# A change to a kernel

A Trainium2 kernel in raw Bass. Each change is traced through the code before it is run; then its result is given, and at the end why.

## The inputs

From the reference program:

~~~python
kernel_name = 'mk_cond_resid_d2_seqx_r2_b44e0b'
_drawn_inputs = setup_inputs
def setup_inputs(seed: int=0):
    np.random.seed(seed)
    _w = jnp.asarray
    def _rec_inputs():
        import jax
        import jax.numpy as jnp
        _rk = jax.random.key(seed)
        x = -0.000125 + 0.9999 * jax.random.normal(jax.random.fold_in(_rk, 1), (8, 512, 2048), jnp.float32)
        _lenS = 512 - jax.random.randint(jax.random.fold_in(_rk, 7), (8,), 0, max(1, 512 // 4) + 1, jnp.int32)
        _lenS2 = 512 - jax.random.randint(jax.random.fold_in(_rk, 8), (8,), 0, max(1, 512 // 4) + 1, jnp.int32)
        itok_B_3_7 = jax.random.randint(jax.random.fold_in(_rk, 11), (8,), 3, 8, jnp.int32)
        itok_B_0_15 = jax.random.randint(jax.random.fold_in(_rk, 12), (8,), 0, 16, jnp.int32)
        return (x, itok_B_3_7, itok_B_0_15)
    x, itok_B_3_7, itok_B_0_15 = _rec_inputs()
    def _L0_cond_setup():
        import jax, jax.numpy as jnp
        import numpy as np
        RANK = 16
        ALPHA = 16.0
        SCALING = ALPHA / RANK
        N_ADAPTERS = 8
        IN_F = 2048
        OUT_F = 2048
        BATCH = 4
        SEQ = 1024
        key = jax.random.key(seed)
        kx, ka, kb, ki = jax.random.split(key, 4)
        x = jax.random.normal(kx, (BATCH, SEQ, IN_F), dtype=jnp.float32)
        A = jax.random.normal(ka, (N_ADAPTERS, OUT_F, RANK), dtype=jnp.float32) * 0.02
        B = jax.random.normal(kb, (N_ADAPTERS, RANK, IN_F), dtype=jnp.float32) * 0.02
        adapter_ids = jax.random.randint(ki, (BATCH,), 0, N_ADAPTERS, dtype=jnp.int32)
        return {'x': x, 'A': A, 'B': B, 'adapter_ids': adapter_ids}
    _L0_cond_all = _L0_cond_setup()
    _L0_cond_in = {k: v for k, v in _L0_cond_all.items() if k in ('A', 'B')}
    del _L0_cond_all
    def _L1_cond_setup():
        import jax, jax.numpy as jnp
        import numpy as np
        SCALING = 16.0 / 16
        key = jax.random.key(seed)
        k1, k2, k3, k4, k5 = jax.random.split(key, 5)
        B, S, D_IN, D_OUT, R, N_ADPT = (8, 1024, 2048, 2048, 16, 16)
        x = jax.random.normal(k1, (B, S, D_IN), dtype=jnp.float32)
        adapter_indices = jax.random.randint(k2, (B,), 0, N_ADPT, dtype=jnp.int32)
        W = jax.random.normal(k3, (D_IN, D_OUT), dtype=jnp.float32) * 0.02
        lora_A = jax.random.normal(k4, (N_ADPT, D_IN, R), dtype=jnp.float32) * 0.02
        lora_B = jax.random.normal(k5, (N_ADPT, R, D_OUT), dtype=jnp.float32) * 0.02
        return {'x': x, 'adapter_indices': adapter_indices, 'W': W, 'lora_A': lora_A, 'lora_B': lora_B}
    _L1_cond_all = _L1_cond_setup()
    _L1_cond_in = {k: v for k, v in _L1_cond_all.items() if k in ('W', 'lora_A', 'lora_B')}
    del _L1_cond_all
    return {'x': x, 'itok_B_3_7': itok_B_3_7, 'itok_B_0_15': itok_B_0_15, 'L0_cond_A': _L0_cond_in['A'], 'L0_cond_B': _L0_cond_in['B'], 'L1_cond_W': _L1_cond_in['W'], 'L1_cond_lora_A': _L1_cond_in['lora_A'], 'L1_cond_lora_B': _L1_cond_in['lora_B']}
def setup_inputs(seed=0):
    import zlib
    import numpy as np
    out = dict(_drawn_inputs(seed))
    spreads = {}
    factors = {}
    for name, (base, spread) in spreads.items():
        noise = np.random.default_rng([zlib.crc32(name.encode()), seed]).standard_normal(out[name].shape)
        drawn = base * np.exp(spread * noise) if base else spread * noise
        out[name] = jnp.asarray(drawn.astype(out[name].dtype))
    for name, factor in factors.items():
        out[name] = (out[name] * factor).astype(out[name].dtype)
    return out
~~~

## The kernel

This version passes the check below. Parts that the changes do not touch are left out, as marked.

~~~python
from contextlib import ExitStack
import concourse.bass as bass
from concourse import mybir
F32 = mybir.dt.float32
F32R = mybir.dt.float32r
I32 = mybir.dt.int32
ALU = mybir.AluOpType
P = 128
P1, P2, P6, P7, P4, P3, P5 = range(7)
PRODUCTS, UNITS = 7, 8
X11, X12, X21, X22 = range(4)
S2, S3 = range(2)
A11, A12, A21, A22 = range(4)
P_PRODUCTS = (P1, P2, P7, P4)
def lora_residual_program(nc, xT, ids0, ids1, A0n, B0, W, A1, B1, yT):
    NB = ids0.shape[1]
    NA0, _, C, R = A0n.shape
    NA1 = B1.shape[0]
    N = xT.shape[3]
    D = C * P
    HC = C // 2
    HD = D // 2
    PAIRS = NB // 2
    LAST = PAIRS * PRODUCTS * UNITS
    BANKS, RAWS, STAGES = 5, 4, 4
    def at(n):
        return n // (PRODUCTS * UNITS), n // UNITS % PRODUCTS, n % UNITS
    def unit(p, o, u):
        return (p * PRODUCTS + o) * UNITS + u
# ... lines 30 to 33 left out
    raw_of, raw_plan = {}, []
    for n in range(LAST):
        p, o, u = at(n)
        raw_of[n] = len(raw_plan)
        raw_plan.append(n)
        if two_blocks(p, o) or (p, o) == (0, P1):
            raw_plan.append(n)
    def main_raw(n):
# ... lines 42 to 53 stand in the diff
    for p in range(PAIRS):
        stage_plan += [("fix", p, q) for q in range(2 * UNITS)] if p == 1 else []
        for kind, half in (("c11", 0), ("c21", 1)):
# ... lines 57 to 68 stand in the diff
    lr_load_at = {use[3] - (2 if i == 4 else 3): i for i, use in enumerate(lr_plan)}
    join_at = {unit(p, P2, 2) if p else unit(0, P4, 1): 2 * p for p in range(PAIRS)}
    join_at |= {unit(p, P3, 2): 2 * p + 1 for p in range(PAIRS)}
    j_split_at = {unit(p, P2, 0) if p else unit(0, P4, 0): 2 * p for p in range(PAIRS)}
    j_split_at |= {unit(p, P3, 0): 2 * p + 1 for p in range(PAIRS)}
    j_load_at = {unit(p, P1, 3) if p else unit(0, P7, 4): 2 * p for p in range(PAIRS)}
# ... lines 75 to 89 left out
    def a0_due(n):
# ... lines 91 to 93 left out
        if due and n >= 4 and due[0] in P_PRODUCTS[1:]:
            return [(P_PRODUCTS.index(due[0]), due[1])]
        return []
# ... lines 97 to 103 stand in the diff
        def sb(name, shape, dt=F32):
            return ctx.enter_context(nc.sbuf_tensor(name, shape, dt))
        def pb(name, shape):
            return ctx.enter_context(nc.psum_tensor(name, shape, F32))
        def sem(name):
            return ctx.enter_context(nc.semaphore(name))
        def hbm(name, shape, dt=F32):
            return nc.dram_tensor(name, shape, dt).ap()
        w_sum = hbm("w_sum", (2, UNITS, P, 2, N))
        lrw = hbm("lrw", (NB, 2 * R, D))
        g_kept = hbm("g_kept", (P, P))
# ... lines 115 to 117 left out
        b_lo = sb("b_lo", [P, HC, N], F32R)
        u2 = sb("u2", [P, UNITS, N])
        u3 = sb("u3", [P, UNITS, N])
# ... lines 121 to 129 stand in the diff
        val = [sb(f"val{i}", [P, N], F32R) for i in range(2)]
        a0_hi = sb("a0_hi", [P, HC, P], F32R)
        a0_lo = sb("a0_lo", [P, HC, P], F32R)
        q1 = sb("q1", [P, 2, N])
        eye = sb("eye", [P, P])
        g_sb = sb("g_sb", [P, P])
        j_raw = sb("j_raw", [P, 4, 2, R])
        j_hi = sb("j_hi", [P, P], F32R)
        j_lo = sb("j_lo", [P, P], F32R)
        ids = sb("ids", [1, 2, NB], I32)
        a0_raw = u3[:, 0:4, :].rearrange("p m n -> p (m n)").rearrange("p (b c r) -> p b c r", b=NB, c=C)
        a1_raw = u3[:, 4:8, :].rearrange("p m n -> p (m n)").rearrange("p (b c r) -> p b c r", b=NB, c=C)
        a0_late = lr_raw[:, :].rearrange("p (b c r) -> p b c r", b=NB, c=HC)
        y_ps = [pb(f"y_ps{i}", [P, N]) for i in range(BANKS)]
        lr_ps = pb("lr_ps", [P, N])
        j_ps = pb("j_ps", [P, N])
        p_ps = pb("p_ps", [P, N])
        ids_loaded = sem("ids_loaded")
# ... lines 148 to 153 stand in the diff
        u3_stored = [sem(f"u3_stored{m}") for m in range(UNITS)]
        a0_loaded = sem("a0_loaded")
        a0_late_loaded = sem("a0_late_loaded")
        a1_loaded = sem("a1_loaded")
# ... lines 158 to 163 stand in the diff
        j_base_done = sem("j_base_done")
        presum_done = sem("presum_done")
        sum_begun = sem("sum_begun")
        postsum_done = sem("postsum_done")
        w_hi_done = sem("w_hi_done")
# ... lines 169 to 174 left out
        t1_done = sem("t1_done")
        unit_done = sem("unit_done")
# ... lines 177 to 185 stand in the diff
        a1_ready = sem("a1_ready")
        p_copied = sem("p_copied")
        p_added = sem("p_added")
        g_copied = sem("g_copied")
        g_done = sem("g_done")
        in_hi_done = sem("in_hi_done")
        in_ready = sem("in_ready")
# ... lines 193 to 197 left out
        j_ready = sem("j_ready")
        join_done = sem("join_done")
        val_hi_done = sem("val_hi_done")
        val_ready = sem("val_ready")
        lr_hi_done = sem("lr_hi_done")
        lr_ready = sem("lr_ready")
        fix_mm_done = sem("fix_mm_done")
        fix_done = sem("fix_done")
        def tile(p, o, m):
            return (p * PRODUCTS + o) * UNITS + m
# ... lines 208 to 212 left out
        def unit_end(n):
            if n in plain_at:
                return unit_done, plain_at[n] + 1
# ... lines 216 to 232 stand in the diff
            pool.memset(eye[:, :], 1.0).then_inc(eye_done, 1)
# ... lines 234 to 245 stand in the diff
                    sp.wait_ge(x_ready, 4 * ((p - 1) * PRODUCTS + user) + j + 1)
                half, b = divmod(i, 2)
                sp.dma_start(x_raw[i][:, 2 * j:2 * j + 2, :], xT[(2 * p + b) * HC + 4 * half + j, :, :, :]
                             ).then_inc(x_loaded[i][j], 16)
            def raw_free(r):
                n = raw_plan[r]
                p, o, u = at(n)
# ... lines 253 to 265 stand in the diff
                if r >= RAWS:
                    raw_free(r - RAWS)
                block = {P1: A11, P2: A12, P6: A22, P4: A22, P3: A12, P5: A21}.get(o)
                kind = {P6: None if p == 0 else S2, P7: S3}.get(o)
                if raw_of[n] != r:
                    block = {P1: A21, P5: A22}.get(o)
                    kind = {P6: S3, P3: S2}.get(o)
# ... lines 273 to 314 stand in the diff
                if kind == "pst":
                    sp.wait_ge(p_added, {0: 0, 1: 4}[p] + m + 1)
                    dst = lrw[:, 0:R, p * HD + m * N:p * HD + (m + 1) * N]
                elif kind == "fix":
                    sp.wait_ge(fix_done, m + 1)
                    dst = yT[m, :, :]
                else:
                    half = kind == "c21"
                    sp.wait_ge(*bank_free(tile(p, P4 if half else P2, m)))
                    dst = c_kept[UNITS * half + m, :, :] if p == 0 else yT[2 * p * C + UNITS * half + m, :, :]
# ... lines 325 to 356 stand in the diff
                    if raw_plan[r - RAWS] == n:
                        load_raw(r)
                if p == 0:
                    if (o, u) in ((P1, 0), (P1, 1), (P1, 2), (P1, 3)):
                        load_x(0, X21, u)
# ... lines 362 to 375 stand in the diff
                    if o == P4 and 2 <= u < 6:
                        load_x(p + 1, X21, u - 2)
                    if o == P3 and 2 <= u < 6:
# ... lines 379 to 392 stand in the diff
                if n + 1 < UNITS:
                    sp.wait_ge(postsum_done, n + 2)
                    store_sum(S3, n + 1)
                if unit(0, P6, 0) <= n + 1 < unit(0, P7, 0):
                    sp.wait_ge(presum_done, presums.index(n + 1) + 1)
# ... lines 398 to 407 left out
                if u in (3, 7) and 0 <= n < LAST:
                    if o in (P2, P4):
                        for t in range(3):
# ... lines 411 to 424 stand in the diff
                sp.wait_ge(u3_stored[m], 16 * PAIRS)
        @block.scalar
        def _(act):
            def w_split(n):
                p, o, u = at(n)
                if n >= 2:
                    act.wait_ge(*unit_end(n - 2))
                if n in presums:
# ... lines 433 to 439 stand in the diff
                    act.wait_ge(*unit_end((q - 1) * UNITS + 4 + j))
                i = {P1: X11, P2: X21, P6: X11, P7: X12, P4: X21, P3: X22, P5: X11}[o]
                if o in (P1, P2, P3):
                    act.wait_ge(x_loaded[i][j], 16 * (p + 1))
                else:
                    act.wait_ge({P6: t2_done, P7: t3_done, P4: t4_done, P5: t1_done}[o], 4 * p + j + 1)
                act.copy(b_hi[:, 2 * j:2 * j + 2, :], x_raw[i][:, 2 * j:2 * j + 2, :]).then_inc(x_hi_done, 1)
            def copy_first(p, m):
                t = tile(p, P1, m)
                act.wait_ge(tile_done, t + 1)
# ... lines 450 to 460 stand in the diff
                    act.wait_ge(*unit_end(P_PRODUCTS[a - 1] * UNITS + 4 + j))
                act.wait_ge(a0_late_loaded if a == 3 else a0_loaded, 16 * NB)
                src = a0_late[:, :, 2 * j:2 * j + 2, :] if a == 3 else \
# ... lines 464 to 472 left out
            def in_split(b, half):
# ... lines 474 to 479 left out
                for which in range(2):
                    act.copy(in_stk[:, :, :, which, 0, :], in_raw[:, which, half * HC:(half + 1) * HC, :]
                             .unsqueeze(2).broadcast_to([P, HC, 2, R])).then_inc(in_hi_done, 1)
            def lr_split(i):
# ... lines 484 to 491 stand in the diff
                    act.wait_ge(join_done, b)
                act.wait_ge(j_loaded, 64 * (b + 1))
                act.copy(j_hi[:, :], j_raw[:, :, :, :].rearrange("p c q r -> p (c q r)")).then_inc(j_hi_done, 1)
            def lrv_split(b):
# ... lines 496 to 498 left out
                act.copy(lrv[:, :], lr_ps[:, :]).then_inc(lrv_hi_done, 1)
            def val_split(b):
                act.wait_ge(join_done, b + 1)
# ... lines 502 to 509 stand in the diff
            def p_copy(g):
                act.wait_ge(*unit_end(4 * g + 3))
                act.copy(q1[:, g, :], p_ps[:, :]).then_inc(p_copied, 1)
            w_split_first = -1
            for n in range(w_split_first, LAST + 1):
                p, o, u = at(n)
                if u in (0, 4) and n > 0:
# ... lines 517 to 524 stand in the diff
                    break
                due = slot_due(n)
# ... lines 527 to 532 left out
                if p == 0:
                    for a, j in a0_due(n):
# ... lines 535 to 542 stand in the diff
                if n in lr_split_at:
                    lr_split(lr_split_at[n])
# ... lines 545 to 549 left out
                    val_split(join_at[n])
                if u in (3, 7) and n >= 0:
# ... lines 552 to 569 stand in the diff
                        return
                    last.then_inc(sum_begun, 1)
                    dve.wait_ge(sum_begun, begun.index(n) + 1)
                for c in range(2):
                    col = (2 * (u % 4) + c - 4 * (u // 4)) * P
                    last = dve.tensor_tensor(raw[:, c, col:col + P], raw[:, c, col:col + P], eye[:, :], ALU.add)
# ... lines 576 to 582 stand in the diff
                dve.wait_ge(w_loaded[r % RAWS], 16 * (r // RAWS + 1))
                dve.tensor_tensor(w_raw[r % RAWS][:, :, :], w_raw[r % RAWS][:, :, :], w_raw[main_raw(n)][:, :, :],
                                  ALU.subtract).then_inc(postsum_done, 1)
# ... lines 586 to 609 left out
            def add(p, o, m):
# ... lines 611 to 617 left out
                if o in (P2, P4):
                    s = stage_at["c11" if o == P2 else "c21", p, m]
                    if s >= STAGES:
                        dve.wait_ge(*stage_free(s - STAGES))
                    dve.tensor_tensor(stage[s % STAGES][:, :], bank[:, :], (u2 if o == P2 else u3)[:, m, :],
                                      ALU.add).then_inc(added, 1)
# ... lines 624 to 639 stand in the diff
                src = a0_late[:, :, 2 * j:2 * j + 2, :] if a == 3 else \
                    a0_raw[:, :, kh * HC + 2 * j:kh * HC + 2 * j + 2, :]
# ... lines 642 to 651 left out
            def in_split(b, half):
                dve.wait_ge(in_hi_done, 2 * (2 * b + half + 1))
                for which in range(2):
                    last = dve.tensor_tensor(in_stk[:, :, :, which, 1, :], in_raw[:, which, half * HC:(half + 1) * HC, :]
                                             .unsqueeze(2).broadcast_to([P, HC, 2, R]),
                                             in_stk[:, :, :, which, 0, :].bitcast(F32), ALU.subtract)
                last.then_inc(in_ready, 1)
# ... lines 659 to 664 stand in the diff
                                  lr_w[i % 2][P // 2:P, :].bitcast(F32), ALU.subtract).then_inc(lr_ready, 1)
            def j_split(b):
                dve.wait_ge(j_hi_done, b + 1)
                dve.tensor_tensor(j_lo[:, :], j_raw[:, :, :, :].rearrange("p c q r -> p (c q r)"),
                                  j_hi[:, :].bitcast(F32), ALU.subtract).then_inc(j_ready, 1)
# ... lines 670 to 680 left out
            def p_add(a, g):
# ... lines 682 to 687 left out
                if a == 3:
                    dve.wait_ge(p_added, 4)
                s = stage_at["pst", int(a == 3), g]
                dve.wait_ge(*stage_free(s - STAGES))
                dve.tensor_tensor(stage[s % STAGES][:, :], p_ps[:, :], q1[:, g, :], ALU.add).then_inc(p_added, 1)
            def fix(q):
# ... lines 694 to 700 stand in the diff
                p, o, u = at(n)
                if u in (0, 4) and n > 0:
                    bp, bo, bu = at(n - 1)
# ... lines 704 to 709 left out
                if n < LAST:
# ... lines 711 to 728 left out
                    if n == 0:
# ... lines 730 to 736 left out
                        dve.tensor_tensor(half[:, 1:4:2, :, :], half[:, 0:1, :, :].broadcast_to([P, 2, 2, R]),
                                          half[:, 2:3, :, :].broadcast_to([P, 2, 2, R]), ALU.add
                                          ).then_inc(j_base_done, 1)
                        dve.wait_ge(j_base_done, 3)
                        dve.tensor_copy(half[:, 0:4:2, :, :], half[:, 1:4:2, :, :]).then_inc(j_base_done, 1)
                    if p == 0:
                        for a, j in a0_due(n):
# ... lines 744 to 750 stand in the diff
                        b, h = stk_at[n]
                        if b % 2 and h:
# ... lines 753 to 758 stand in the diff
                    if n in lrv_at:
                        lrv_split(lrv_at[n])
# ... lines 761 to 780 left out
        def _(pe):
# ... lines 782 to 793 left out
            def join(b):
# ... lines 795 to 803 left out
                pe.matmul(j_ps[:, :], j_lo[:, :], lrv[:, :], start=False, stop=True).then_inc(join_done, 1)
            def lr_out(p, o, m, out, start):
                b, half = {P2: (0, 0), P4: (0, 1), P3: (1, 0), P5: (1, 1)}[o]
# ... lines 807 to 823 stand in the diff
                    pe.wait_ge(p_copied, 1)
                if j == 0 and a:
# ... lines 826 to 834 left out
            def g_mm(kh, j):
                pe.wait_ge(a1_ready, kh + 1)
                for c in (2 * j, 2 * j + 1):
                    for k, (a0, a1) in enumerate(((a0_hi, 0), (a0_hi, 1), (a0_lo, 0))):
                        pe.matmul(j_ps[:, a1 * P:(a1 + 1) * P], a0[:, c, :], lr_w[a1][:, c * P:(c + 1) * P],
                                  start=(kh == 0 and c == 0 and k == 0), stop=(kh == 1 and c == HC - 1 and k > 0),
                                  skip_group_check=True)
            for n in range(LAST):
# ... lines 843 to 848 left out
                for t in range(4):
# ... lines 850 to 854 left out
                    for c in range(2):
                        for w, x in ((w_hi, b_hi), (w_hi, b_lo), (w_lo, b_hi)):
                            last = pe.matmul(bank[:, :], w[n % 2][:, c, t * P:(t + 1) * P], x[:, 2 * j + c, :],
                                             start=(j == 0 and c == 0 and w is w_hi and x is b_hi),
                                             stop=(j == 3 and c == 1 and w is w_lo and not in_group))
                    if t == 3 and n in plain_at and not finds_p(n):
                        last.then_inc(unit_done, 1)
                    if j == 3 and in_group:
# ... lines 863 to 879 stand in the diff
                    in_mm(2 * p + (o == P7), 0, (j,))
                if (o, u) in ((P1, 7), (P4, 7)):
                    pe.wait_ge(x_ready, 4 * (q + 1) + 2)
                    in_mm(2 * p + (o == P4), 1, (0, 1))
# ... lines 884 to 891 stand in the diff
    import concourse.bacc as bacc
# ... lines 893 to 919 left out
~~~

## The check

Each version is built for the chip and then run in the instruction-level simulator with its race detector on. The run must end, and the outputs must be finite and agree with the reference within bounds. A version can fail by a data race, a semaphore race, a deadlock, NaN or inf, wrong values, a read of memory that it has not written, or a refusal by the build. The simulator fills memory that was never written with NaN and refuses most reads of bytes that still belong to an earlier tile.

## Change 1, to the kernel above

~~~diff
--- before.py
+++ after.py
@@ -42,12 +42,11 @@
         return raw_of[n] % RAWS
     def second_raw(n):
         return (raw_of[n] + 1) % RAWS
-    kept, stores = {}, [0] * RAWS
-    for o, kind in ((P1, S3), (P6, S2)):
-        for u in range(UNITS):
-            r = raw_of[unit(0, o, u)] + (o == P1)
-            stores[r % RAWS] += 1
-            kept[kind, u] = r, stores[r % RAWS]
+    s3_stores, stores = {}, [0] * RAWS
+    for u in range(UNITS):
+        r = raw_of[u] + 1
+        stores[r % RAWS] += 1
+        s3_stores[r] = stores[r % RAWS]
     presums = [n for n in range(LAST) if two_blocks(*at(n)[:2]) or diagonal(*at(n))]
     begun = [n for n in presums if two_blocks(*at(n)[:2]) and diagonal(*at(n))]
     stage_plan = []
@@ -57,12 +56,11 @@
             for g in range(2):
                 stage_plan += [(kind, p, 4 * g + t) for t in range(4)]
                 stage_plan += [("pst", half, g)] if p == 0 else []
-        stage_plan += [("tmp", p, m) for m in range(UNITS)]
     stage_at = {use: s for s, use in enumerate(stage_plan)}
-    lr_plan = [(0, 1, 0, unit(0, P4, 5)), (0, 1, 1, unit(0, P3, 5)), (0, 0, 0, unit(0, P5, 5)),
+    lr_plan = [(0, 1, 0, unit(0, P3, 2)), (0, 1, 1, unit(0, P3, 5)), (0, 0, 0, unit(0, P5, 5)),
                (0, 0, 1, unit(1, P1, 2))]
     for p in range(1, PAIRS):
-        lr_plan += [(p, 0, 0, unit(p, P1, 5)), (p, 0, 1, unit(p, P7, 6)), (p, 1, 0, unit(p, P4, 5)),
+        lr_plan += [(p, 0, 0, unit(p, P1, 5)), (p, 0, 1, unit(p, P7, 6)), (p, 1, 0, unit(p, P3, 2)),
                     (p, 1, 1, unit(p, P3, 5))]
     lr_index = {use[:3]: i for i, use in enumerate(lr_plan)}
     lr_split_at = {use[3]: i for i, use in enumerate(lr_plan)}
@@ -97,7 +95,7 @@
     def finds_p(n):
         return n // UNITS in P_PRODUCTS
     def adds_lr(p, o):
-        return {P2: p > 0, P4: p > 0, P3: True}.get(o, False)
+        return {P2: p > 0, P4: p > 0, P3: True, P5: True}.get(o, False)
     plain = [n for n in range(LAST) if n % 4 != 3 or finds_p(n) or adds_lr(*at(n)[:2])]
     plain_at = {n: i for i, n in enumerate(plain)}
     with ExitStack() as ctx:
@@ -121,9 +119,12 @@
         w_raw = [sb(f"w_raw{i}", [P, 2, N]) for i in range(RAWS)]
         w_hi = [sb(f"w_hi{i}", [P, 2, N], F32R) for i in range(2)]
         w_lo = [sb(f"w_lo{i}", [P, 2, N], F32R) for i in range(2)]
-        stage = [sb(f"stage{i}", [P, N]) for i in range(STAGES)]
+        stage_all = sb("stage_all", [P, STAGES, N])
+        stage = [stage_all[:, i, :] for i in range(STAGES)]
         lr_raw = sb("lr_raw", [P, HD])
+        lr_more = stage_all[:, 0:2, :].rearrange("p s n -> p (s n)")
         lr_w = [sb(f"lr_w{i}", [P, HD], F32R) for i in range(2)]
+        s2 = [u3[:, 4 + 2 * i:6 + 2 * i, :] for i in range(2)]
         in_raw = sb("in_raw", [P, 2, C, R])
         in_stk = sb("in_stk", [P, HC, 2, 2, 2, R], F32R)
         lrv = sb("lrv", [P, N], F32R)
@@ -148,6 +149,7 @@
         x_loaded = [[sem(f"x_loaded{i}{j}") for j in range(4)] for i in range(4)]
         w_loaded = [sem(f"w_loaded{i}") for i in range(RAWS)]
         w_stored = [sem(f"w_stored{i}") for i in range(RAWS)]
+        s2_stored = [sem(f"s2_stored{i}") for i in range(2)]
         stage_stored = [sem(f"stage_stored{i}") for i in range(STAGES)]
         fix_loaded = [sem(f"fix_loaded{i}") for i in range(STAGES)]
         u2_stored = [sem(f"u2_stored{m}") for m in range(UNITS)]
@@ -158,6 +160,8 @@
         b1_copied = sem("b1_copied")
         in_loaded = sem("in_loaded")
         lr_loaded = sem("lr_loaded")
+        lr_more_loaded = sem("lr_more_loaded")
+        lr_less_done = sem("lr_less_done")
         j_loaded = sem("j_loaded")
         g_stored = sem("g_stored")
         eye_done = sem("eye_done")
@@ -177,9 +181,7 @@
         tile_done = sem("tile_done")
         first_copied = sem("first_copied")
         added = sem("added")
-        last_copied = sem("last_copied")
-        last_lr_done = sem("last_lr_done")
-        c12_done = sem("c12_done")
+        c22_done = sem("c22_done")
         a0_hi_done = sem("a0_hi_done")
         a0_ready = sem("a0_ready")
         a1_hi_done = sem("a1_hi_done")
@@ -216,17 +218,16 @@
             p, o, u = at(n)
             return tile_done, tile(p, o, u) + 1
         def stage_free(s):
-            kind, p, m = stage_plan[s]
-            if kind == "tmp":
-                return c12_done, UNITS * p + m + 1
-            return stage_stored[s % STAGES], 16 * sum(k != "tmp" for k, _, _ in stage_plan[s % STAGES:s + 1:STAGES])
+            return stage_stored[s % STAGES], 16 * (s // STAGES + 1)
         def lr_w_free(i):
             p, b, half, _ = lr_plan[i]
             if p == 0 and b == 0:
                 return fix_mm_done, UNITS * (half + 1)
-            if (b, half) == (1, 1):
-                return last_lr_done, UNITS * (p + 1)
-            return tile_done, tile(p, {(0, 0): P2, (0, 1): P4, (1, 0): P3}[b, half], 7) + 1
+            return tile_done, tile(p, {(0, 0): P2, (0, 1): P4, (1, 0): P3, (1, 1): P5}[b, half], 7) + 1
+        def w_tile(n):
+            if n // UNITS == P6:
+                return s2[n % 2]
+            return w_raw[main_raw(n)]
         block = ctx.enter_context(nc.Block())
         @block.gpsimd
         def _(pool):
@@ -234,12 +235,80 @@
             pool.wait_ge(eye_done, 1)
             pool.affine_select(eye[:, :], eye[:, :], pattern=[[-1, P]], compare_op=ALU.is_equal, fill=0.0,
                                base=0, channel_multiplier=1).then_inc(eye_done, 1)
+            def id0(b):
+                return pool.value_load(ids[0:1, 0, b:b + 1], min_val=0, max_val=NA0 - 1)
+            def id1(b):
+                return pool.value_load(ids[0:1, 1, b:b + 1], min_val=0, max_val=NA1 - 1)
+            def load_in(b):
+                if b:
+                    pool.wait_ge(in_ready, 2 * b)
+                for which, src, a in ((0, B0, id0(b)), (1, A1, id1(b))):
+                    pool.dma_start(in_raw[:, which, :, :], src[bass.ds(a, 1), :, :, :].rearrange("a p c r -> (a p) c r")
+                                 ).then_inc(in_loaded, 16)
+            def load_lr(i):
+                p, b, half, _ = lr_plan[i]
+                if i == 0:
+                    pool.wait_ge(b1_copied, 16 * NB)
+                    pool.wait_ge(a0_ready, 4 * len(P_PRODUCTS))
+                else:
+                    pool.wait_ge(lr_ready, i)
+                for h in ((0, 1) if b else (half,)):
+                    for g in range(2):
+                        pool.wait_ge(*stage_free(stage_at["pst", h, g]))
+                for c in range(4):
+                    pool.dma_start(lr_raw[2 * R * c:2 * R * (c + 1), :], lrw[2 * p + b, :, half * HD:(half + 1) * HD]
+                                   ).then_inc(lr_loaded, 16)
+                if (b, half) == (1, 0):
+                    for s in range(2):
+                        last = max(k for k, (kind, q, _) in enumerate(stage_plan) if k % STAGES == s and q <= p
+                                   or k % STAGES == s and kind == "pst")
+                        pool.wait_ge(*stage_free(last))
+                    for c in range(4):
+                        pool.dma_start(lr_more[2 * R * c:2 * R * (c + 1), :], lrw[2 * p + b, :, HD:D]
+                                       ).then_inc(lr_more_loaded, 16)
+            def load_j(b):
+                if b:
+                    pool.wait_ge(j_ready, b)
+                else:
+                    pool.wait_ge(j_base_done, 4)
+                    pool.wait_ge(g_stored, 16)
+                src = g_kept[b * R:(b + 1) * R, b * R:(b + 1) * R].unsqueeze(1).broadcast_to([R, 4, R])
+                for d in range(2):
+                    for s in range(2):
+                        row = d * P // 2 + s * R
+                        pool.dma_start(j_raw[row:row + R, :, 1, :], src).then_inc(j_loaded, 16)
+            pool.dma_start(ids[:, 0, :], ids0).then_inc(ids_loaded, 16)
+            pool.dma_start(ids[:, 1, :], ids1).then_inc(ids_loaded, 16)
+            pool.wait_ge(ids_loaded, 32)
+            for b in range(NB):
+                pool.dma_start(a0_raw[:, b, :, :], A0n[bass.ds(id0(b), 1), :, :, :].rearrange("a p c r -> (a p) c r")
+                               ).then_inc(a0_loaded, 16)
+            load_in(0)
+            for b in range(NB):
+                pool.dma_start(a1_raw[:, b, :, :], A1[bass.ds(id1(b), 1), :, :, :].rearrange("a p c r -> (a p) c r")
+                               ).then_inc(a1_loaded, 16)
+            for n in range(LAST):
+                p, o, u = at(n)
+                if (n, p) == (unit(0, P2, 0), 0):
+                    for b in range(NB):
+                        pool.dma_start(a0_late[:, b, :, :], A0n[bass.ds(id0(b), 1), :, HC:C, :]
+                                       .rearrange("a p c r -> (a p) c r")).then_inc(a0_late_loaded, 16)
+                    for b in range(NB):
+                        pool.dma_start(lrw[b, R:2 * R, :], B1[bass.ds(id1(b), 1), :, :].rearrange("a r n -> (a r) n")
+                                       ).then_inc(b1_copied, 16)
+                if p + 1 < PAIRS and (o, u) == (P4, 1):
+                    load_in(2 * p + 2)
+                if (o, u) == (P2, 0):
+                    load_in(2 * p + 1)
+                if (p, o, u) == (0, P6, 0):
+                    pool.wait_ge(g_done, 1)
+                    pool.dma_start(g_kept, g_sb[:, :]).then_inc(g_stored, 16)
+                if n in lr_load_at:
+                    load_lr(lr_load_at[n])
+                if n in j_load_at:
+                    load_j(j_load_at[n])
         @block.sync
         def _(sp):
-            def id0(b):
-                return sp.value_load(ids[0:1, 0, b:b + 1], min_val=0, max_val=NA0 - 1)
-            def id1(b):
-                return sp.value_load(ids[0:1, 1, b:b + 1], min_val=0, max_val=NA1 - 1)
             def load_x(p, i, j):
                 if p:
                     user = {X11: P5, X12: P7, X21: P4, X22: P3}[i]
@@ -253,13 +322,14 @@
                 if raw_of[n] == r:
                     if (p, o) == (0, P1):
                         sp.wait_ge(postsum_done, u + 1)
+                    elif (p, o) == (0, P6):
+                        sp.wait_ge(presum_done, presums.index(n) + 1)
                     else:
                         sp.wait_ge(w_ready, n + 1)
-                elif o != P1:
+                elif o == P1:
+                    sp.wait_ge(w_stored[r % RAWS], 16 * s3_stores[r])
+                else:
                     sp.wait_ge(presum_done, presums.index(n) + 1)
-                for s, k in kept.values():
-                    if s == r:
-                        sp.wait_ge(w_stored[s % RAWS], 16 * k)
             def load_raw(r):
                 n = raw_plan[r]
                 p, o, u = at(n)
@@ -273,42 +343,19 @@
                 if kind is None:
                     src = W[block, u, :, :, :]
                 else:
-                    s, k = kept[kind, u]
-                    sp.wait_ge(w_stored[s % RAWS], 16 * k)
+                    if kind == S3:
+                        k = raw_of[u] + 1
+                        sp.wait_ge(w_stored[k % RAWS], 16 * s3_stores[k])
+                    else:
+                        sp.wait_ge(s2_stored[u % 2], 16 * (u // 2 + 1))
                     src = w_sum[kind, u, :, :, :]
                 sp.dma_start(w_raw[r % RAWS][:, :, :], src).then_inc(w_loaded[r % RAWS], 16)
             def store_sum(kind, u):
-                slot = kept[kind, u][0] % RAWS
-                sp.dma_start(w_sum[kind, u, :, :, :], w_raw[slot][:, :, :]).then_inc(w_stored[slot], 16)
-            def load_in(b):
-                if b:
-                    sp.wait_ge(in_ready, 2 * b)
-                for which, src, a in ((0, B0, id0(b)), (1, A1, id1(b))):
-                    sp.dma_start(in_raw[:, which, :, :], src[bass.ds(a, 1), :, :, :].rearrange("a p c r -> (a p) c r")
-                                 ).then_inc(in_loaded, 16)
-            def load_lr(i):
-                p, b, half, _ = lr_plan[i]
-                if i == 0:
-                    sp.wait_ge(b1_copied, 16 * NB)
-                    sp.wait_ge(a0_ready, 4 * len(P_PRODUCTS))
-                else:
-                    sp.wait_ge(lr_ready, i)
-                for g in range(2):
-                    sp.wait_ge(*stage_free(stage_at["pst", half, g]))
-                for c in range(4):
-                    sp.dma_start(lr_raw[2 * R * c:2 * R * (c + 1), :], lrw[2 * p + b, :, half * HD:(half + 1) * HD]
-                                 ).then_inc(lr_loaded, 16)
-            def load_j(b):
-                if b:
-                    sp.wait_ge(j_ready, b)
-                else:
-                    sp.wait_ge(j_base_done, 4)
-                    sp.wait_ge(g_stored, 16)
-                src = g_kept[b * R:(b + 1) * R, b * R:(b + 1) * R].unsqueeze(1).broadcast_to([R, 4, R])
-                for d in range(2):
-                    for s in range(2):
-                        row = d * P // 2 + s * R
-                        sp.dma_start(j_raw[row:row + R, :, 1, :], src).then_inc(j_loaded, 16)
+                if kind == S2:
+                    sp.dma_start(w_sum[S2, u, :, :, :], s2[u % 2]).then_inc(s2_stored[u % 2], 16)
+                    return
+                slot = (raw_of[u] + 1) % RAWS
+                sp.dma_start(w_sum[S3, u, :, :, :], w_raw[slot][:, :, :]).then_inc(w_stored[slot], 16)
             def store_stage(use):
                 s = stage_at[use]
                 kind, p, m = use
@@ -325,32 +372,24 @@
                 sp.dma_start(dst, stage[s % STAGES][:, :]).then_inc(stage_stored[s % STAGES], 16)
             def load_fix(q):
                 s = stage_at["fix", 1, q]
+                if s % STAGES < 2:
+                    sp.wait_ge(lr_less_done, 1)
                 sp.wait_ge(*stage_free(s - STAGES))
                 sp.wait_ge(*stage_free(stage_at["c21" if q >= UNITS else "c11", 0, q % UNITS]))
                 sp.dma_start(stage[s % STAGES][:, :], c_kept[q, :, :]).then_inc(fix_loaded[s % STAGES], 16)
             def store_last(p, m):
+                sp.wait_ge(c22_done, UNITS * p + m + 1)
+                sp.dma_start(yT[(2 * p + 1) * C + UNITS + m, :, :], u3[:, m, :]).then_inc(u3_stored[m], 16)
                 sp.wait_ge(*bank_free(tile(p, P5, m)))
-                sp.dma_start(yT[(2 * p + 1) * C + UNITS + m, :, :], u3[:, m, :]).then_inc(u3_stored[m], 16)
-                sp.wait_ge(c12_done, UNITS * p + m + 1)
                 sp.dma_start(yT[(2 * p + 1) * C + m, :, :], u2[:, m, :]).then_inc(u2_stored[m], 16)
-            sp.dma_start(ids[:, 0, :], ids0).then_inc(ids_loaded, 16)
-            sp.dma_start(ids[:, 1, :], ids1).then_inc(ids_loaded, 16)
             load_x(0, X11, 0)
             load_raw(0)
             load_x(0, X11, 1)
             load_raw(2)
-            sp.wait_ge(ids_loaded, 32)
-            load_in(0)
-            for b in range(NB):
-                sp.dma_start(a0_raw[:, b, :, :], A0n[bass.ds(id0(b), 1), :, :, :].rearrange("a p c r -> (a p) c r")
-                             ).then_inc(a0_loaded, 16)
             load_x(0, X11, 2)
             load_raw(1)
             load_x(0, X11, 3)
             load_raw(3)
-            for b in range(NB):
-                sp.dma_start(a1_raw[:, b, :, :], A1[bass.ds(id1(b), 1), :, :, :].rearrange("a p c r -> (a p) c r")
-                             ).then_inc(a1_loaded, 16)
             for n in range(-1, LAST + 1):
                 p, o, u = at(n)
                 for r in range(RAWS, len(raw_plan)):
@@ -362,14 +401,6 @@
                     if o == P1 and u >= 4:
                         load_x(0, X12, u - 4)
                         load_x(0, X22, u - 4)
-                    if (o, u) == (P2, 4):
-                        for b in range(NB):
-                            sp.dma_start(a0_late[:, b, :, :], A0n[bass.ds(id0(b), 1), :, HC:C, :]
-                                         .rearrange("a p c r -> (a p) c r")).then_inc(a0_late_loaded, 16)
-                    if (o, u) == (P6, 4):
-                        for b in range(NB):
-                            sp.dma_start(lrw[b, R:2 * R, :], B1[bass.ds(id1(b), 1), :, :].rearrange("a r n -> (a r) n")
-                                         ).then_inc(b1_copied, 16)
                 if 0 <= n < LAST and p + 1 < PAIRS:
                     if o == P7 and 2 <= u < 6:
                         load_x(p + 1, X12, u - 2)
@@ -379,14 +410,6 @@
                         load_x(p + 1, X22, u - 2)
                     if o == P5 and 1 <= u < 5:
                         load_x(p + 1, X11, u - 1)
-                    if (o, u) == (P4, 1):
-                        load_in(2 * p + 2)
-                if 0 <= p < PAIRS and (o, u) == (P2, 0):
-                    load_in(2 * p + 1)
-                if n in lr_load_at:
-                    load_lr(lr_load_at[n])
-                if n in j_load_at:
-                    load_j(j_load_at[n])
                 if p == 1 and o == P1:
                     load_fix(2 * u)
                     load_fix(2 * u + 1)
@@ -411,14 +434,11 @@
                             store_stage(("c11" if o == P2 else "c21", p, u - 3 + t))
                     if o == P5:
                         store_last(p, u - 3)
-                if (o, u) == (P6, 0) and p == 0:
-                    sp.wait_ge(g_done, 1)
-                    sp.dma_start(g_kept, g_sb[:, :]).then_inc(g_stored, 16)
                 if p == 1 and o == P1:
                     store_stage(("fix", 1, 2 * u))
                     store_stage(("fix", 1, 2 * u + 1))
             for s in range(STAGES):
-                uses = sum(k != "tmp" for k, _, _ in stage_plan[s::STAGES])
+                uses = len(stage_plan[s::STAGES])
                 sp.wait_ge(stage_stored[s], 16 * uses)
             for m in range(UNITS):
                 sp.wait_ge(u2_stored[m], 16 * PAIRS)
@@ -433,7 +453,7 @@
                     act.wait_ge(presum_done, presums.index(n) + 1)
                 else:
                     act.wait_ge(w_loaded[main_raw(n)], 16 * (raw_of[n] // RAWS + 1))
-                act.copy(w_hi[n % 2][:, :, :], w_raw[main_raw(n)][:, :, :]).then_inc(w_hi_done, 1)
+                act.copy(w_hi[n % 2][:, :, :], w_tile(n)[:, :, :]).then_inc(w_hi_done, 1)
             def x_split(q, j):
                 p, o = divmod(q, PRODUCTS)
                 if q:
@@ -450,11 +470,6 @@
                 if p:
                     act.wait_ge(u2_stored[m], 16 * p)
                 act.copy(u2[:, m, :], y_ps[t % BANKS][:, :]).then_inc(first_copied, 1)
-            def copy_last(p, m):
-                t, s = tile(p, P5, m), stage_at["tmp", p, m]
-                act.wait_ge(tile_done, t + 1)
-                act.wait_ge(*stage_free(s - STAGES))
-                act.copy(stage[s % STAGES][:, :], y_ps[t % BANKS][:, :]).then_inc(last_copied, 1)
             def a0_split(a, j):
                 kh = a % 2
                 if a:
@@ -484,8 +499,11 @@
                 if i >= 2:
                     act.wait_ge(*lr_w_free(i - 2))
                 else:
-                    act.wait_ge(*unit_end(unit(0, P2, 7)))
-                act.wait_ge(lr_loaded, 64 * (i + 1))
+                    act.wait_ge(*unit_end(unit(0, P2, 5)))
+                if lr_plan[i][1:3] == (1, 0):
+                    act.wait_ge(lr_less_done, lr_plan[i][0] + 1)
+                else:
+                    act.wait_ge(lr_loaded, 64 * (i + 1))
                 act.copy(lr_w[i % 2][:, :], lr_raw[:, :]).then_inc(lr_hi_done, 1)
             def j_split(b):
                 if b:
@@ -502,8 +520,7 @@
                 if b == 2:
                     act.wait_ge(fix_mm_done, 2 * UNITS)
                 elif b > 2:
-                    act.wait_ge(*((last_lr_done, UNITS * (b // 2)) if b % 2 else
-                                  (tile_done, tile(b // 2 - 1, P4, 7) + 1)))
+                    act.wait_ge(tile_done, tile(b // 2 - 1, P5 if b % 2 else P4, 7) + 1)
                 elif b == 1:
                     pass
                 act.copy(val[b % 2][:, :], j_ps[:, :]).then_inc(val_hi_done, 1)
@@ -517,8 +534,6 @@
                     bp, bo, bu = at(n - 1)
                     if bo == P1:
                         copy_first(bp, bu)
-                    if bo == P5:
-                        copy_last(bp, bu)
                     if bp == 0 and bo == P1:
                         p_copy(bu // 4)
                 if n == LAST:
@@ -535,8 +550,8 @@
                         a0_split(a, j)
                     if (o, u) in ((P1, 2), (P2, 1)):
                         a1_split(o)
-                    if (o, u) == (P6, 0):
-                        act.wait_ge(*unit_end(unit(0, P2, 7)))
+                    if (o, u) == (P2, 6):
+                        act.wait_ge(*unit_end(unit(0, P2, 5)))
                         act.copy(g_sb[:, :], j_ps[:, P:2 * P]).then_inc(g_copied, 1)
                 if n in stk_at:
                     in_split(*stk_at[n])
@@ -552,18 +567,18 @@
                     for t in range(3):
                         if o == P1:
                             copy_first(p, u - 3 + t)
-                        if o == P5:
-                            copy_last(p, u - 3 + t)
         @block.vector
         def _(dve):
             def w_add(n):
                 p, o, u = at(n)
-                raw = w_raw[main_raw(n)]
+                raw = w_tile(n)
                 dve.wait_ge(w_loaded[main_raw(n)], 16 * (raw_of[n] // RAWS + 1))
                 if two_blocks(p, o):
                     r = raw_of[n] + 1
                     dve.wait_ge(w_loaded[r % RAWS], 16 * (r // RAWS + 1))
-                    last = dve.tensor_tensor(raw[:, :, :], raw[:, :, :], w_raw[r % RAWS][:, :, :],
+                    if (p, o) == (0, P6) and u > 1:
+                        dve.wait_ge(s2_stored[u % 2], 16 * (u // 2))
+                    last = dve.tensor_tensor(raw[:, :, :], w_raw[main_raw(n)][:, :, :], w_raw[r % RAWS][:, :, :],
                                              ALU.subtract if o == P3 else ALU.add)
                     if n not in begun:
                         last.then_inc(presum_done, 1)
@@ -576,7 +591,7 @@
                 last.then_inc(presum_done, 1)
             def w_split(n):
                 dve.wait_ge(w_hi_done, n + 1)
-                dve.tensor_tensor(w_lo[n % 2][:, :, :], w_raw[main_raw(n)][:, :, :],
+                dve.tensor_tensor(w_lo[n % 2][:, :, :], w_tile(n)[:, :, :],
                                   w_hi[n % 2][:, :, :].bitcast(F32), ALU.subtract).then_inc(w_ready, 1)
             def w_second(n):
                 r = raw_of[n] + 1
@@ -624,16 +639,18 @@
                 elif o == P7:
                     if p:
                         dve.wait_ge(u3_stored[m], 16 * p)
+                    elif m >= 4:
+                        dve.wait_ge(s2_stored[m // 2 % 2], 64)
                     dve.tensor_tensor(u3[:, m, :], bank[:, :], u2[:, m, :], ALU.add).then_inc(added, 1)
                 else:
                     dve.tensor_tensor(u2[:, m, :], bank[:, :], u2[:, m, :], ALU.add).then_inc(added, 1)
             def add_last(p, m):
-                t, s = tile(p, P5, m), stage_at["tmp", p, m]
-                dve.wait_ge(last_lr_done, UNITS * p + m + 1)
+                t = tile(p, P5, m)
+                bank = y_ps[t % BANKS]
+                dve.wait_ge(tile_done, t + 1)
                 dve.wait_ge(added, bank_free(tile(p, P3, m))[1])
-                dve.tensor_tensor(u3[:, m, :], y_ps[t % BANKS][:, :], u3[:, m, :], ALU.add).then_inc(added, 1)
-                dve.wait_ge(last_copied, UNITS * p + m + 1)
-                dve.tensor_tensor(u2[:, m, :], u2[:, m, :], stage[s % STAGES][:, :], ALU.add).then_inc(c12_done, 1)
+                dve.tensor_tensor(u3[:, m, :], bank[:, :], u3[:, m, :], ALU.add).then_inc(c22_done, 1)
+                dve.tensor_tensor(u2[:, m, :], bank[:, :], u2[:, m, :], ALU.add).then_inc(added, 1)
             def a0_split(a, j):
                 kh = a % 2
                 dve.wait_ge(a0_hi_done, 4 * a + j + 1)
@@ -659,6 +676,10 @@
             def in_sum(b):
                 dve.tensor_tensor(in_raw[:, :, HC:C, :], in_raw[:, :, HC:C, :], in_raw[:, :, 0:HC, :], ALU.add
                                   ).then_inc(in_summed, 1)
+            def lr_less(i):
+                dve.wait_ge(lr_loaded, 64 * (i + 1))
+                dve.wait_ge(lr_more_loaded, 64 * (lr_plan[i][0] + 1))
+                dve.tensor_tensor(lr_raw[:, :], lr_raw[:, :], lr_more, ALU.subtract).then_inc(lr_less_done, 1)
             def lr_split(i):
                 dve.wait_ge(lr_hi_done, i + 1)
                 dve.tensor_tensor(lr_w[i % 2][P // 2:P, :], lr_raw[P // 2:P, :],
@@ -694,7 +715,7 @@
                 s = stage_at["fix", 1, q]
                 dve.wait_ge(fix_loaded[s % STAGES], 16 * sum(k == "fix" for k, _, _ in stage_plan[s % STAGES:s + 1:STAGES]))
                 dve.wait_ge(fix_mm_done, q + 1)
-                dve.tensor_tensor(stage[s % STAGES][:, :], j_ps[:, :], stage[s % STAGES][:, :], ALU.add
+                dve.tensor_tensor(stage[s % STAGES][:, :], (j_ps, p_ps)[q % 2][:, :], stage[s % STAGES][:, :], ALU.add
                                   ).then_inc(fix_done, 1)
             dve.wait_ge(eye_done, 2)
             for n in range(-1, LAST + 1):
@@ -744,7 +765,7 @@
                             a0_split(a, j)
                         if (o, u) in ((P1, 2), (P2, 1)):
                             a1_split(o)
-                        if (o, u) == (P6, 0):
+                        if (o, u) == (P2, 6):
                             dve.wait_ge(g_copied, 1)
                             dve.tensor_tensor(g_sb[:, :], j_ps[:, 0:P], g_sb[:, :], ALU.add).then_inc(g_done, 1)
                     if n in stk_at:
@@ -753,6 +774,8 @@
                             in_sum(b)
                         in_split(b, h)
                     if n in lr_split_at:
+                        if lr_plan[lr_split_at[n]][1:3] == (1, 0):
+                            lr_less(lr_split_at[n])
                         lr_split(lr_split_at[n])
                     if n in j_split_at:
                         j_split(j_split_at[n])
@@ -807,17 +830,13 @@
                 i = lr_index[p, b, half]
                 pe.wait_ge(val_ready, 2 * p + b + 1)
                 pe.wait_ge(lr_ready, i + 1)
-                return pe.matmul(out[:, :], lr_w[i % 2][:, m * P:(m + 1) * P], val[b][:, :], start=start, stop=True,
-                                 skip_group_check=o == P5)
-            def last_lr(p, m):
-                pe.wait_ge(last_copied, UNITS * p + m + 1)
-                lr_out(p, P5, m, y_ps[tile(p, P5, m) % BANKS], False).then_inc(last_lr_done, 1)
+                return pe.matmul(out[:, :], lr_w[i % 2][:, m * P:(m + 1) * P], val[b][:, :], start=start, stop=True)
             def fix(q):
-                if q:
-                    pe.wait_ge(fix_done, q)
-                else:
-                    pe.wait_ge(val_ready, 2)
-                lr_out(0, P4 if q >= UNITS else P2, q % UNITS, j_ps, True).then_inc(fix_mm_done, 1)
+                if q > 1:
+                    pe.wait_ge(fix_done, q - 1)
+                else:
+                    pe.wait_ge(*((val_ready, 2), (p_added, 6))[q])
+                lr_out(0, P4 if q >= UNITS else P2, q % UNITS, (j_ps, p_ps)[q % 2], True).then_inc(fix_mm_done, 1)
             def p_mm(n, a, g, j):
                 pe.wait_ge(a0_ready, 4 * a + j + 1)
                 if j == 0 and a == 0 and g:
@@ -863,17 +882,15 @@
                         last = lr_out(p, o, m, bank, False)
                     if j == 3:
                         last.then_inc(tile_done, 1)
-                    if j == 0 and t < 2 and n and at(n - 1)[1] == P5:
-                        last_lr(at(n - 1)[0], at(n - 1)[2] - 1 + t)
-                    if j == 3 and o == P5 and t >= 2:
-                        last_lr(p, m - 2)
                     if t == 0 and n in join_at:
                         join(join_at[n])
                     if p == 1 and o == P1 and t % 2:
                         fix(2 * u + t // 2)
                 if finds_p(n):
-                    if o in (P1, P2) and g:
-                        g_mm(o, j)
+                    if o == P1 and g:
+                        g_mm(0, j)
+                    if o == P2 and 2 <= u < 6:
+                        g_mm(1, u - 2)
                     a = P_PRODUCTS.index(o)
                     p_mm(n, a, g, j).then_inc(unit_done, 1)
                 if o in (P1, P7) and g == 0:
@@ -884,8 +901,6 @@
                 if (o, u) in ((P2, 0), (P3, 0)):
                     pe.wait_ge(x_ready, 4 * q + 4)
                     in_mm(2 * p + (o == P3), 1, (2, 3))
-            last_lr(PAIRS - 1, UNITS - 2)
-            last_lr(PAIRS - 1, UNITS - 1)
 _INS = ["xT", "ids0", "ids1", "A0n", "B0", "W", "A1", "B1"]
 def kernel(x, itok_B_3_7, itok_B_0_15, L0_cond_A, L0_cond_B, L1_cond_W, L1_cond_lora_A, L1_cond_lora_B):
     import numpy as np
~~~

### Trace

1. Hunks in order.
- `kept` becomes `s3_stores`, covering S3 only.
- `tmp` leaves `stage_plan`. `lr_plan` use (p,1,0) moves to `unit(p, P3, 2)`.
- `adds_lr` gains P5, so `plain` grows.
- `stage` becomes slices of `stage_all`. `lr_more` views slots 0 and 1, and `s2` views `u3[:, 4:8]`.
- Semaphores `s2_stored`, `lr_more_loaded`, `lr_less_done`, `c22_done` arrive. `last_copied`, `last_lr_done`, `c12_done` go.
- `stage_free`, `lr_w_free` are rewritten. `w_tile` is new.
- Loads of ids, A0, A1, B1, `in_raw`, `lr_raw`, `j_raw` and the G store move from sync to gpsimd.
- `raw_free`, `load_raw`, `store_sum`, `load_fix`, `store_last` change.
- ACT loses `copy_last`. The G copy moves to (P2,6).
- DVE gains `lr_less`, a P7 wait and a new `add_last`. `fix` alternates `j_ps` and `p_ps`.
- PE: `last_lr` goes and `g_mm(1, u - 2)` runs at P2 units 2 to 5.

2. Does `s2` land on live bytes? It covers `a1_raw`, whose last readers are `a1_split` at (P2,1). DVE first writes `s2` for P6 unit 0, later in its own stream. ACT's A1 read precedes the DVE residual there, judging by the `a1_hi_done` semaphore; the body is left out. `w_tile` tests `n // UNITS == P6`, which is pair 0 only.

3. Reuse of `s2`: unit 2 waits `s2_stored[0]` >= 16, unit 3 `s2_stored[1]` >= 16, unit 7 `s2_stored[1]` >= 48. ACT's earlier read is covered because DVE `w_split` two units before waited `w_hi_done`. Sync stores unit u only after `presum_done`, whose increment follows the diagonal add where there is one. Could sync be late? It stores n+1 during its trip n, while the raw tiles of n+1 were requested at n-1, so the chain advances. In P7, m=4,5 wait `s2_stored[0]` >= 64 and m=6,7 wait `s2_stored[1]` >= 64, four stores each. The indices match: `m // 2 % 2` is 0, 0, 1, 1.

4. Raw slots: P6's sum no longer stays in `w_raw`, so `presum_done` frees both inputs. For P1, raws are 2u and 2u+1, so S3 stores use slots 1, 3, 1, 3 with counts 1, 1, 2, 2. `s3_stores[r]` holds exactly those, and the slot is reloaded only after that count. In pair 1, S2 reads wait `16 * (u // 2 + 1)`, which matches.

5. Does gpsimd, with its pacing removed, overwrite anything early?
- `a0_late` is the first occupant of `lr_raw`.
- `load_in(b)` waits `in_ready` 2b, both halves of sample b-1.
- `load_j` waits `j_ready` b, and its first trip waits `j_base_done` 4 and `g_stored`.
- `load_lr(0)` waits `a0_ready` 16, so the late A0 is consumed, and `b1_copied` 128.
- Later `load_lr(i)` waits `lr_ready` i.

`ids` is awaited at 32 before any `value_load`.

6. `load_lr(0)` needs both halves of the stored products. `stage_plan` for pair 0 has 20 entries: pst at 4, 9, 14, 19. `stage_free` gives `16 * (s // 4 + 1)`, and every entry is now stored, so the counts hold. Entry 19 comes from DVE's trip (P3,0), before the (P3,2) trip that blocks in `lr_less`. Sync's omitted lines around 398 to 424 place that last store. The visible pattern puts last tiles at the following unit, needing nothing after (P3,2). No cycle shows.

7. `lr_more` occupies slots 0 and 1. In pair 0 the last users are entries 16 and 17. The expression excludes fix entries, as q=1 exceeds p=0. In pair 1, entries run 20 to 51 and the last are 48 and 49. The next writer in pair 1 is `load_fix`, guarded by `lr_less_done` 1 when `s % STAGES < 2`. In later pairs it is DVE's own add, after `lr_less`. The view is 2 × 512 = 1024 columns, equal to HD. Four DMAs give 64 per pair.

8. Are the values right? P3 reaches only u2 and now carries half 0 minus half 1. P5 carries half 1 and its bank goes into both u3 and u2. Thus u2 receives half 0 and u3 half 1, on every row of the stacked factor. ACT takes `lr_less_done` p+1 before the high part, so the DVE low part is ordered through ACT.

9. `lr_w` reuse: i=2 waits P3 tile 7; i=3 at (1,P1,2) waits P5 tile 7; i=4 waits 8 fixes; i=5 waits 16; i=6 waits P2 of pair 1; i=7 waits P4. Each is the true last reader. For i=0,1, `unit_end(unit(0, P2, 5))` follows the last `g_mm`, since `p_mm` increments after it and the Trainium skill's TensorE page says matmuls complete in program order.

10. `g_mm(1, u - 2)`: unit 2 uses chunk 0, unit 5 chunk 3. Earlier `p_mm` waits covered chunk j at unit j, so A0 is ready. The next overwrite of chunk j waits unit 4+j, after its use at j+2. The G copy waits unit 5, and DVE then waits `g_copied`, so `j_ps` has one reader at a time.

11. `fix`: q=0 waits `val_ready` 2, which ends reads of `j_ps`. q=1 waits `p_added` 6, the last read of `p_ps`. From q=2, `fix_done` q-1 covers fix q-2, the previous tenant of that bank. P products occur only in pair 0. `join` waits stand in lines left out; its bank's last fix is now q=14, earlier than before.

12. `add_last`: `tile_done` covers the whole group, since `lr_out` becomes `last`. For P5 the unit is in `plain`, so `unit_done` is raised at t=3 as for P3. `added` is raised on the second read, so the bank is held through both. The wait on P3's `added` orders u2. `store_last` takes `c22_done` for u3 and `added` for u2, one count per tile each. P1 and P7 of the next pair wait the stores.

13. Operands: stage and `s2` are SBUF access patterns, sliced like `a0_raw`. No operand pair starts in different quadrants, and gpsimd touches no PSUM. SBUF does not grow.

14. No fault was found. The riskiest access is the `lr_more` load over stage slots 0 and 1, closed by `pool.wait_ge(*stage_free(last))` before it and `lr_less_done` after. What remains is gpsimd ordering against lines not printed. The forecast is a pass.

Verdict before the run: it passes the check (chance of passing: 80 in 100).

### Result

The version passed the check. It also gave the right result on a Trainium2 chip.

## Why change 1 passed

A near version deadlocked:

~~~text
DeadlockException: Deadlock detected!
simulate(): machine quiescent with 41 timeline(s) still parked — deadlock:
  core 0 I-1177: parked on SemWait { wait: SyncWait { sync_type: semaphore, id: 167, ant_name: Some("w_ready"), wait_mode: sem_ge_imm, wait_value: Some(40), wait_reg: None }, receive_overhead_ns: 0 }
  core 0 I-2438: parked on SemWait { wait: SyncWait { sync_type: semaphore, id: 158, ant_name: Some("lr_less_done"), wait_mode: sem_ge_imm, wait_value: Some(1), wait_reg: None }, receive_overhead_ns: 8 }
[cut]
~~~

From that version to this one:

~~~diff
--- before.py
+++ after.py
@@ -58,8 +58,8 @@
                 stage_plan += [("pst", half, g)] if p == 0 else []
     stage_at = {use: s for s, use in enumerate(stage_plan)}
-    lr_plan = [(0, 1, 0, unit(0, P4, 5)), (0, 1, 1, unit(0, P3, 5)), (0, 0, 0, unit(0, P5, 5)),
+    lr_plan = [(0, 1, 0, unit(0, P3, 2)), (0, 1, 1, unit(0, P3, 5)), (0, 0, 0, unit(0, P5, 5)),
                (0, 0, 1, unit(1, P1, 2))]
     for p in range(1, PAIRS):
-        lr_plan += [(p, 0, 0, unit(p, P1, 5)), (p, 0, 1, unit(p, P7, 6)), (p, 1, 0, unit(p, P4, 5)),
+        lr_plan += [(p, 0, 0, unit(p, P1, 5)), (p, 0, 1, unit(p, P7, 6)), (p, 1, 0, unit(p, P3, 2)),
                     (p, 1, 1, unit(p, P3, 5))]
     lr_index = {use[:3]: i for i, use in enumerate(lr_plan)}
~~~

The tightest place is the first `lr_less`. It needs `lr_more_loaded`, and `load_lr` issues those loads only after `pool.wait_ge(*stage_free(stage_at["pst", h, g]))` for h in (0, 1) and for the last users of stage slots 0 and 1. In pair 0, `("pst", 1, 1)` is entry 19, and entries 16 and 17 are c21 tiles; all are written by DVE from results of product P4.

The line that keeps it right is `(0, 1, 0, unit(0, P3, 2))`: DVE reaches `lr_less` after every P4 result has been added.

In the near version the use stood at `unit(0, P4, 5)`. DVE would block there in `lr_less` on a load that needs `("pst", 1, 1)`, whose P product needs P4 unit 7. DVE also makes `w_ready`, which gates the matmuls of the remaining P4 units, so the circle closes. The message fits: one timeline is parked on `lr_less_done` at 1, the first such wait, and another on `w_ready` at 40. With P4 numbered 4 (fifth in `P1, P2, P6, P7, P4, P3, P5 = range(7)`), its units in pair 0 are 32 to 39, so 40 is the value for the last P4 unit. The cut message does not print DVE's own wait; that it is the load's semaphore is likely. The `(p, 1, 0, ...)` move matters likewise, since c21 stores of the same pair are awaited.

The trace in hindsight. The forecast was right. Step 6 decided it: entry 19 is stored from adds before (P3,2), the very point on which the near version hung. Its count is right: pair 0 gives 16 tiles and 4 pst entries, with pst at 4, 9, 14 and 19. Step 7's last users, 16 and 17 in pair 0 and 48 and 49 in pair 1, also recount correctly. Step 2 leaned on the omitted `a1_split` body, step 6 on the omitted sync and DVE loop lines, and step 11 on the omitted `join` waits. The result settles those doubts for this run: no hang and no reported race, and the chip run gave the right result.

To carry over. When a load is made to wait for buffers that the consuming engine itself still fills, check that the instruction waiting on that load comes, in that engine's stream, after the last fill and after everything the last fill needs from that engine.
